# A change to a kernel

A Trainium2 kernel in raw Bass. Each change is traced through the code before it is run; then its result is given, and at the end why.

## The inputs

From the reference program:

~~~python
kernel_name = 'mk_seq_postln_d1_jaxref_r4_f91004'
_drawn_inputs = setup_inputs
def setup_inputs(seed: int=0):
    np.random.seed(seed)
    _w = jnp.asarray
    def _L0_attn_setup():
        import jax, jax.numpy as jnp
        import numpy as np
        B_SZ, L, D, N, R = (2, 512, 512, 128, 128)
        key = jax.random.key(seed)
        ks = jax.random.split(key, 8)
        s = lambda k, shape: jax.random.normal(k, shape, jnp.float32) * 0.02
        return {'x': jax.random.normal(ks[0], (B_SZ, L, D), jnp.float32), 'norm_w': jnp.ones((D,), jnp.float32), 'select_proj_w': s(ks[1], (D, D)), 'select_proj_b': jnp.zeros((D,), jnp.float32), 'select_gate': jnp.ones((D,), jnp.float32), 'x_proj_w': s(ks[2], (R + 2 * N, D)), 'dt_proj_w': s(ks[3], (D, R)), 'dt_proj_b': jnp.zeros((D,), jnp.float32), 'A_log': s(ks[4], (D, N)), 'D_param': jnp.ones((D,), jnp.float32), 'out_proj_w': s(ks[5], (D, D))}
    _L0_attn_in = _L0_attn_setup()
    def _L0_ffn_setup():
        import jax, jax.numpy as jnp
        import numpy as np
        DIM_IN = 512
        DIM_HIDDEN = 2048
        key = jax.random.key(seed)
        k_x, k_g, k_u, k_d = jax.random.split(key, 4)
        s_in = 1.0 / np.sqrt(DIM_IN)
        s_hid = 1.0 / np.sqrt(DIM_HIDDEN)
        x = jax.random.normal(k_x, (4, 512, DIM_IN), dtype=jnp.float32)
        w_gate = jax.random.uniform(k_g, (DIM_HIDDEN, DIM_IN), jnp.float32, -s_in, s_in)
        w_up = jax.random.uniform(k_u, (DIM_HIDDEN, DIM_IN), jnp.float32, -s_in, s_in)
        w_down = jax.random.uniform(k_d, (DIM_IN, DIM_HIDDEN), jnp.float32, -s_hid, s_hid)
        return {'x': x, 'w_gate': w_gate, 'w_up': w_up, 'w_down': w_down}
    _L0_ffn_in = _L0_ffn_setup()
    _d = {'L0_attn_x': _L0_attn_in['x'], 'L0_attn_norm_w': _L0_attn_in['norm_w'], 'L0_attn_select_proj_w': _L0_attn_in['select_proj_w'], 'L0_attn_select_proj_b': _L0_attn_in['select_proj_b'], 'L0_attn_select_gate': _L0_attn_in['select_gate'], 'L0_attn_x_proj_w': _L0_attn_in['x_proj_w'], 'L0_attn_dt_proj_w': _L0_attn_in['dt_proj_w'], 'L0_attn_dt_proj_b': _L0_attn_in['dt_proj_b'], 'L0_attn_A_log': _L0_attn_in['A_log'], 'L0_attn_D_param': _L0_attn_in['D_param'], 'L0_attn_out_proj_w': _L0_attn_in['out_proj_w'], 'L0_ffn_w_gate': _L0_ffn_in['w_gate'], 'L0_ffn_w_up': _L0_ffn_in['w_up'], 'L0_ffn_w_down': _L0_ffn_in['w_down']}
    _x0 = _d['L0_attn_x']
    _d['L0_attn_x'] = jax.random.normal(jax.random.fold_in(jax.random.key(seed), 1), (2, 1024, 512), dtype=_x0.dtype)
    del _x0
    return _d
def setup_inputs(seed=0):
    import zlib
    import numpy as np
    out = dict(_drawn_inputs(seed))
    spreads = {'L0_attn_norm_w': (1.0, 0.2),
     'L0_attn_select_proj_b': (0.0, 0.8),
     'L0_attn_select_gate': (1.0, 0.6),
     'L0_attn_dt_proj_b': (0.0, 0.8),
     'L0_attn_D_param': (1.0, 0.2)}
    factors = {'L0_attn_dt_proj_w': 8.0, 'L0_attn_A_log': 38.692}
    for name, (base, spread) in spreads.items():
        noise = np.random.default_rng([zlib.crc32(name.encode()), seed]).standard_normal(out[name].shape)
        drawn = base * np.exp(spread * noise) if base else spread * noise
        out[name] = jnp.asarray(drawn.astype(out[name].dtype))
    for name, factor in factors.items():
        out[name] = (out[name] * factor).astype(out[name].dtype)
    return out
~~~

## The kernel

This version passes the check below. Parts that the changes do not touch are left out, as marked.

~~~python
from contextlib import ExitStack
import concourse.bass as bass
from concourse import mybir
BATCH, SEQ, D, N, R, HID = 2, 1024, 512, 128, 128, 2048
P = 128
KB = D // P
TB = 128
CHUNKS = SEQ // TB
TC = BATCH * TB
TOK = BATCH * SEQ
HB = HID // P
XP = R + 2 * N
NV = 4
G = 4
GP = P // G
BS = 8
BLOCKS = SEQ // BS
PER_CHUNK = TB // BS
WIN = 2 * GP
WINDOWS = SEQ // WIN
H_RING = 6
U_RING = 5
E_RING = 4
CZ_RING = 3
W_RING = 2
WT = 2 * KB * P
TILES = HB + 2 * KB
SLOTS = 2
HB_RING = 4
TILES_14 = 3
TILES_IN_A = 8
P_SLOT = {2: 1, 5: 2, 8: 3}
EXP_SLOT = {0: 0, 3: 1, 6: 2, 9: 3}
EMPTIED_BY = {"ms": "root", "sel": "gate", "xp": "xpc", "dtp": "pre", "ut": "utc", "yt": "ymc", "outp": "ln1",
              "vt": "vtc", "gu": "act", "down": "dnc", "back": "ln2"}
PARTS = {"sel": 2, "outp": 2, "gu": 2, "down": 4}
AHEAD = ("ms", "sel", "xp", "dtp", "ut")
PIECES = ("xn", "xs", "c1", "c2", "c3", "c4", "xd", "ya", "gm", "gp")
GROUP = 2 * SLOTS
# ... lines 40 to 55 left out
LAST = CHUNKS - 1
UNITS = CHUNKS + 1
def halves(x):
    return (0, 1) if x < LAST else (x - LAST,)
def stages_behind(x):
    both, ws, wide = x < LAST, halves(x), int(x < LAST - 1)
# ... lines 62 to 67 left out
    for w in ws:
        yield from [("yt", w, 2 + wide), ("ymc", w, 2)]
        if x == UNITS - 1:
            for j in range(TILES_IN_A, HB):
                yield "tile", j, 0
        yield from [("outp", 2 * w, 3), ("outp", 2 * w + 1, 3 + wide), ("ln1", w, 2 * w if both else 4)]
    for w in ws:
        yield from [("vt", w, 3), ("vtc", w, 2)]
    first, second = (2, 2 + wide) if both else (0, 2)
# ... lines 77 to 107 left out
        first = stage in EMPTIED_BY and j % PARTS.get(stage, 1) == 0
# ... lines 109 to 134 left out
def build(nc, xT, x_rows, vecs, d_row, sel_wT, xproj_wT, dt_wT, out_wT, A_log, gu_w, down_w, out_rows):
    f32 = mybir.dt.float32
    ALU = mybir.AluOpType
    ACT = mybir.ActivationFunctionType
    ctx = ExitStack()
    with ctx:
        def sb(name, shape):
            return ctx.enter_context(nc.sbuf_tensor(name, shape, f32))
        def ps(name, shape):
            return ctx.enter_context(nc.psum_tensor(name, shape, f32))
        def sem(name):
            return ctx.enter_context(nc.semaphore(name))
        ident = sb("ident", [P, P])
        mean_mat = sb("mean_mat", [P, P])
        spread = sb("spread", [P, GP])
        one = sb("one", [P, 1])
# ... lines 151 to 158 left out
        A = sb("A", [P, KB, N])
# ... lines 160 to 162 left out
        w_out = sb("w_out", [P, KB, D])
        dt = [sb(f"dt{i}", [P, KB, TC]) for i in range(2)]
        BCt = [sb(f"BCt{i}", [P, 2, TC]) for i in range(2)]
        dexp = sb("dexp", [P, E_RING, BATCH * BS, GP])
        a = [sb(f"a{i}", [P, BATCH, BS, D]) for i in range(2)]
        u_bc = sb("u_bc", [P, U_RING, BATCH * D])
        h = sb("h", [P, H_RING, BATCH * D])
        cz = sb("cz", [P, GP * (CZ_RING * BATCH * BS + 1)])
        U = sb("U", [P, KB, TC])
        pre = sb("pre", [P, 2, TC])
        t_both = sb("t_both", [P, 2, 2, TC])
# ... lines 174 to 177 left out
        y_sb = sb("y_sb", [P, 2, D])
# ... lines 179 to 192 left out
        def x_tok(x, w):
            return flat_U[:, 0:D] if x == LAST else x_tok_all[:, w, :]
        def v(x, w):
            return flat_U[:, D:] if x == LAST else v_all[:, w, :]
        def ymodT(x, w):
            return w_dt[:, :] if x == LAST else ymodT_all[:, w, :]
        def squares(x):
            if x == LAST:
                return pre[:, :, :].rearrange("p k t -> p (k t)")
            return gated_all[:, KB:KB + 2, :, :].rearrange("p b w t -> p (b w t)")
        def vT(x):
            if x == LAST:
                return flat_xp[:, 0:D].rearrange("p (k t) -> p k t", k=KB)
            if x > LAST:
                return vT_all[:, :, 1, :]
            return vT_all[:, :, :, :].rearrange("p k w t -> p k (w t)")
        def vT_of(x, w):
            return vT_all[:, :, w, :] if x < LAST else vT(x)
        def hidden(x, blocks):
            if x == LAST:
                return flat_sel.rearrange("p (b t) -> p b t", b=HB)[:, blocks, :]
            if x > LAST:
                return gated_all[:, blocks, 1, :]
            return gated_all[:, :, :, :].rearrange("p b w t -> p b (w t)")[:, blocks, :]
        def columns_of(x):
            return P * len(halves(x))
        def tile_of(x, j):
            if x == LAST:
                return tiles_14[j % TILES_14]
            if x > LAST:
                flat = a[j // TILES_IN_A % 2][:, :, :, :].rearrange("p b t d -> p (b t d)")
                return flat[:, j % TILES_IN_A * WT:(j % TILES_IN_A + 1) * WT]
            return w_ring[:, (TILES * x + j) % W_RING, :]
        def loaded(x, j):
            if x == LAST:
                return d_w14[j % TILES_14], 16 * (j // TILES_14 + 1)
            if x > LAST:
                return d_w15[j % (2 * TILES_IN_A)], 16 * (j // (2 * TILES_IN_A) + 1)
            return d_w[(TILES * x + j) % W_RING], 16 * ((TILES * x + j) // W_RING + 1)
        def window_of(x, w):
            return 2 * min(x, LAST) + w
        banks = ps("banks", [P, 8, D])
        p_ps = banks[:, 0:G, :]
        m_ps = banks[:, G:G + BATCH, :]
        y_ps = banks[:, 6, :]
        work = banks[:, 7, :]
        u_scratch = nc.dram_tensor("u_scratch", [SEQ, BATCH, D], f32, kind="Internal").ap()
# ... lines 240 to 244 left out
        d_u = [sem(f"d_u{i}") for i in range(U_RING)]
        d_w = [sem(f"d_w{i}") for i in range(W_RING)]
        d_w14 = [sem(f"d_w14_{i}") for i in range(TILES_14)]
        d_w15 = [sem(f"d_w15_{i}") for i in range(2 * TILES_IN_A)]
        s_const, s_ident, s_zero, s_spread, s_gates, s_A = (
            sem(s) for s in ("s_const", "s_ident", "s_zero", "s_spread", "s_gates", "s_A"))
        s_work = sem("s_work")
        s_dexp, s_p, s_exp, s_cz, s_m, s_h, s_y, s_ycp = (
            sem(s) for s in ("s_dexp", "s_p", "s_exp", "s_cz", "s_m", "s_h", "s_y", "s_ycp"))
        s_sq, s_xw, s_ms, s_rms, s_xn, s_sel, s_mask, s_xs, s_xp, s_dtp = (
            sem(s) for s in ("s_sq", "s_xw", "s_ms", "s_rms", "s_xn", "s_sel", "s_mask", "s_xs", "s_xp", "s_dtp"))
        s_soft, s_relu, s_c1, s_c2, s_dt, s_u, s_ut = (
            sem(s) for s in ("s_soft", "s_relu", "s_c1", "s_c2", "s_dt", "s_u", "s_ut"))
# ... lines 258 to 274 left out
        first_scan = sum(1 for stage, x, _ in turns if stage in AHEAD and x == 0)
        def bank(stage, x, j):
            turn = turns[stage, x, j]
            if turn < first_scan:
                return banks_before[turn % len(banks_before)]
            if turn >= first_tail:
                return banks_behind[(turn - first_tail) % len(banks_behind)]
            return work
        def free(stage, x, j):
            turn = turns[stage, x, j]
            if turn < first_scan:
                return turn - len(banks_before) + 1
            if turn >= first_tail:
                return max(first_tail, turn - len(banks_behind) + 1)
            return turn
        def emptied(stage, x, j):
            return turns[stage, x, j] + 1
# ... lines 292 to 299 left out
            def x_window(x, w):
                if x == LAST:
                    e.wait_ge(s_ut, BATCH * CHUNKS)
                elif x:
                    e.wait_ge(s_outp, 2 * min(x, LAST) - 1 + w)
                e.dma_start(x_tok(x, w), x_rows[window_of(x, w)]).then_inc(d_xt[w], 16)
# ... lines 306 to 346 left out
        def piece_behind(e, x, stage, j):
# ... lines 348 to 363 left out
            elif stage == "gm":
                e.wait_ge(s_sg, 2 * (n + 1))
                e.tensor_tensor(pair, pair, sg[:, ring, 0:columns_of(x)], ALU.mult).then_inc(s_gm, 1)
            elif stage == "gp":
                e.wait_ge(s_gm, n + 1)
                e.tensor_tensor(pair, pair, up[:, ring, 0:columns_of(x)], ALU.mult).then_inc(s_gated, 1)
        def gpsimd(e):
            e.memset(ident[:, :], 0.0).then_inc(s_ident, 1)
            e.wait_ge(s_ident, 1)
            e.affine_select(out=ident[:, :], in_=ident[:, :], compare_op=ALU.not_equal, fill=1.0, base=0,
                            pattern=[[-1, P]], channel_multiplier=1).then_inc(s_ident, 1)
            e.memset(cz[:, :], 0.0).then_inc(s_zero, 1)
            e.memset(h[:, H_RING - 1, :], 0.0).then_inc(s_zero, 1)
            e.wait_ge(s_ident, 2)
            e.tensor_tensor(spread[:, :], ident[:, 0:GP], ident[:, GP:2 * GP], ALU.add).then_inc(s_spread, 1)
            for g in (2, 3):
                e.wait_ge(s_spread, g - 1)
                e.tensor_tensor(spread[:, :], spread[:, :], ident[:, g * GP:(g + 1) * GP], ALU.add
                                ).then_inc(s_spread, 1)
            e.wait_ge(s_spread, 3)
            def diagonals(k, blk):
                q = KB * blk + k
                if blk % PER_CHUNK == 0:
                    e.wait_ge(s_dt, 2 * (blk // PER_CHUNK) + k // 2 + 1)
                if q >= E_RING:
                    e.wait_ge(s_p, q - E_RING + 1)
                first = BS * (blk % PER_CHUNK)
                steps = dt[blk // PER_CHUNK % 2][:, k, :].rearrange("p (b t) -> p b t", b=BATCH)[:, :, first:first + BS]
                shape = [P, BATCH, BS, GP]
                e.tensor_tensor(dexp[:, q % E_RING, :, :].rearrange("p (b t) j -> p b t j", b=BATCH),
                                spread[:, :].unsqueeze(1).unsqueeze(1).to_broadcast(shape),
                                steps.unsqueeze(3).to_broadcast(shape), ALU.mult).then_inc(s_dexp, 1)
            for blk in range(2):
                for k in range(KB):
                    diagonals(k, blk)
            for t in range(SEQ):
                c, blk, s = t // TB, t // BS, t % BS
                if s % 2 == 0:
                    if blk + 2 < BLOCKS:
                        e.wait_ge(s_m, BATCH * (t + 1))
                        diagonals(s // 2, blk + 2)
                else:
                    for slot in range(SLOTS * (t % TB - 1), SLOTS * (t % TB + 1)):
                        for stage, x, j in plans[c].get(slot, ()):
                            if stage in PIECES:
                                e.wait_ge(s_m, BATCH * (t + 1))
                            piece_before(e, x, stage, j)
                            piece_behind(e, x, stage, j)
        def vector(e):
# ... lines 413 to 418 left out
            e.wait_ge(d_vec, 16)
            e.tensor_scalar(half_gate[:, :], sel_g, 0.5, None, ALU.mult).then_inc(s_gates, 1)
            e.wait_ge(s_gates, 1)
            e.tensor_tensor(half_gate_bias[:, :], half_gate[:, :], sel_b, ALU.mult).then_inc(s_gates, 1)
            for slot in sorted(plans[-1]):
                for stage, x, j in plans[-1][slot]:
                    piece_before(e, x, stage, j)
            e.wait_ge(s_work, first_scan)
            e.wait_ge(s_zero, 2)
            for t in range(SEQ):
                c, blk, s, tl = t // TB, t // BS, t % BS, t % TB
                if s == 0:
                    e.wait_ge(s_exp, KB * (blk + 1))
                for b in range(BATCH):
                    if t:
                        e.wait_ge(s_h, BATCH * (t - 1) + b + 1)
                    e.tensor_tensor(m_ps[:, b, :], a[blk % 2][:, b, s, :],
                                    h[:, (t - 1) % H_RING, b * D:(b + 1) * D], ALU.mult).then_inc(s_m, 1)
                e.wait_ge(d_u[t % U_RING], 16 * (t // U_RING + 1))
                if t >= H_RING:
                    e.wait_ge(s_y, t - H_RING + 1)
                if tl == 0:
                    e.wait_ge(s_work, emptied("xp", c, 0))
                for b in range(BATCH):
                    e.wait_ge(s_m, BATCH * t + b + 1)
                    part = slice(b * D, (b + 1) * D)
                    e.scalar_tensor_tensor(h[:, t % H_RING, part], u_bc[:, t % U_RING, part],
                                           BCt[c % 2][:, 0, b * TB + tl:b * TB + tl + 1], m_ps[:, b, :], ALU.mult, ALU.add
                                           ).then_inc(s_h, 1)
            for slot in sorted(plans[CHUNKS]):
                for stage, x, j in plans[CHUNKS][slot]:
                    piece_behind(e, x, stage, j)
        def scalar(e):
            def log_table():
                e.preload_act_table_set("natural_log_exp_and_others")
            def before(x, stage, j):
                T = dt[x % 2]
# ... lines 456 to 461 left out
                elif stage == "sq":
                    e.wait_ge(d_x, 16 * (x + 1))
                    if x >= 2:
                        e.wait_ge(s_dexp, KB * PER_CHUNK * (x - 1))
                        e.wait_ge(s_u, 2 * (x - 1))
                    e.activation(T[:, :, :], U[:, :, :], ACT.Square).then_inc(s_sq, 1)
                    e.wait_ge(s_sq, x + 1)
                    if x == 0:
                        e.wait_ge(d_vec, 16)
                    for k in range(KB):
                        e.activation(U[:, k, :], U[:, k, :], ACT.Copy, scale=norm_w[:, k:k + 1]).then_inc(s_xw, 1)
                elif stage == "root":
                    log_table()
# ... lines 475 to 477 left out
                    else:
                        e.wait_ge(s_dtp, 2 * x)
                    e.activation(rstd[:, :], bank("ms", x, 0)[:, 0:TC], ACT.Ln, bias=eps_rms[:, :]).then_inc(s_work, 1)
                    e.wait_ge(s_work, emptied("ms", x, 0))
                    e.activation(rstd[:, :], rstd[:, :], ACT.Exp, scale=-0.5).then_inc(s_rms, 1)
                elif stage == "gate":
                    e.wait_ge(s_sel, 2 * x + j + 1)
                    if x == 0 and j == 0:
                        e.wait_ge(s_gates, 2)
                    for k in (2 * j, 2 * j + 1):
                        last = e.activation(T[:, k, :], bank("sel", x, j)[:, k % 2 * TC:(k % 2 + 1) * TC], ACT.Tanh,
                                            bias=half_gate_bias[:, k:k + 1], scale=half_gate[:, k:k + 1])
                    last.then_inc(s_work, 1)
                elif stage == "mask":
                    e.wait_ge(s_work, emptied("sel", x, j))
                    e.activation(T[:, both, :], T[:, both, :], ACT.Identity, bias=half[:, :], scale=0.5
                                 ).then_inc(s_mask, 1)
                elif stage == "xpc":
                    e.wait_ge(s_xp, 3 * x + j + 1)
                    if j < 2:
                        if x >= 2:
                            e.wait_ge(*((s_cz, PER_CHUNK * (x - 1)) if j else (s_h, BATCH * TB * (x - 1))))
                        dst = BCt[x % 2][:, j, :]
                    else:
                        e.wait_ge(s_xn, 2 * (x + 1))
                        dst = xp_out[:, :]
                    e.activation(dst, bank("xp", x, j)[:, 0:TC], ACT.Copy).then_inc(s_work, 1)
                elif stage == "pre":
                    e.wait_ge(s_dtp, 2 * x + j + 1)
                    if 2 * x + j:
                        e.wait_ge(s_dt, 2 * x + j)
                    for i in range(2):
                        last = e.activation(pre[:, i, :], bank("dtp", x, j)[:, i * TC:(i + 1) * TC], ACT.Identity,
                                            bias=dt_b[:, 2 * j + i:2 * j + i + 1])
                    last.then_inc(s_work, 1)
                elif stage == "soft":
                    n = 5 * (2 * x + j)
                    log_table()
                    e.wait_ge(s_work, emptied("dtp", x, j))
                    if 2 * x + j:
                        e.wait_ge(s_c2, 2 * x + j)
# ... lines 519 to 538 left out
            def layer_norm(src, turn, x, w, n):
# ... lines 540 to 553 left out
                e.activation(rows, rows, ACT.Copy, scale=stat[:, 4:5]).then_inc(s_ln, 1)
            def place_free(x, j, ahead):
                gone = j - ahead
                if gone < HB:
                    e.wait_ge(s_gu, HB * x + gone + 1)
                else:
                    e.wait_ge(s_down, 4 * KB * x + 2 * (gone - HB) + 2)
            def behind(x, stage, j):
                if stage == "tile":
# ... lines 563 to 567 left out
                    elif x == LAST:
                        if j == 0:
                            e.wait_ge(s_xp, 3 * CHUNKS)
                        elif j == 1:
                            e.wait_ge(s_dexp, KB * PER_CHUNK * LAST)
                            e.wait_ge(s_u, 2 * LAST)
                        elif j == 2:
                            e.wait_ge(d_us, 16 * BATCH * CHUNKS)
                        else:
                            place_free(x, j, TILES_14)
                    elif j < TILES_IN_A:
                        e.wait_ge(s_m, BATCH * (SEQ - BS))
                    elif j < 2 * TILES_IN_A:
                        e.wait_ge(s_m, BATCH * SEQ)
                    else:
                        place_free(x, j, 2 * TILES_IN_A)
                    src = gu_w[j] if j < HB else down_w[(j - HB) // 2, (j - HB) % 2]
                    e.dma_start(tile_of(x, j), src).then_inc(loaded(x, j)[0], 16)
                elif stage == "ymc":
                    e.wait_ge(s_yt, window_of(x, j) + 1)
                    if x == LAST:
                        e.wait_ge(s_dtp, 2 * CHUNKS)
                    elif x and j == halves(x)[0]:
                        e.wait_ge(s_down, 4 * KB * min(x, LAST))
                    e.activation(ymodT(x, j), bank("yt", x, j), ACT.Copy).then_inc(s_work, 1)
                elif stage == "ln1":
                    e.wait_ge(s_outp, window_of(x, j) + 1)
                    if x == LAST:
                        e.wait_ge(s_dt, 2 * CHUNKS)
                    layer_norm(bank("outp", x, j), emptied("outp", x, j), x, j, norms[stage, x, j])
                elif stage == "vtc":
# ... lines 599 to 605 left out
                elif stage == "act":
# ... lines 607 to 612 left out
                    if x == LAST and j == 0:
                        e.wait_ge(s_sel, 2 * CHUNKS)
                    e.activation(gate, src[:, 0:cols], ACT.Tanh, scale=0.5).then_inc(s_th, 1)
                    e.activation(hidden(x, j), src[:, 0:cols], ACT.Copy)
                    e.activation(up[:, ring, 0:cols], src[:, TC:TC + cols], ACT.Copy).then_inc(s_work, 1)
                    e.wait_ge(s_th, n + 1)
                    e.activation(gate, gate, ACT.Identity, bias=half[:, :], scale=0.5).then_inc(s_sg, 1)
                elif stage == "dnc":
                    e.wait_ge(s_down, 4 * (KB * x + j + 1))
                    e.activation(vT(x)[:, j, :], bank("down", x, j)[:, 0:columns_of(x)], ACT.Copy).then_inc(s_work, 1)
                elif stage == "ln2":
                    e.wait_ge(s_back, window_of(x, j) + 1)
                    layer_norm(bank("back", x, j), emptied("back", x, j), x, j, norms[stage, x, j])
                    e.wait_ge(s_ln, 6 * (norms[stage, x, j] + 1))
                    e.dma_start(out_rows[window_of(x, j)], v(x, j)).then_inc(d_out[j], 16)
            def columns(blk):
                c, first = blk // PER_CHUNK, BS * (blk % PER_CHUNK)
                if blk % PER_CHUNK == 0:
                    e.wait_ge(s_work, emptied("xp", c, 0))
                if blk >= CZ_RING:
                    e.wait_ge(s_y, BS * (blk - CZ_RING + 1))
                width = GP * BATCH * BS
                start = GP - 1 + width * (blk % CZ_RING)
                e.activation(cz[:, start:start + width].rearrange("p (b t z) -> p b t z", b=BATCH, z=GP)[:, :, :, 0],
                             BCt[c % 2][:, 1, :].rearrange("p (b t) -> p b t", b=BATCH)[:, :, first:first + BS], ACT.Copy
                             ).then_inc(s_cz, 1)
            def exponents(blk, k, src):
                e.wait_ge(s_p, KB * blk + k + 1)
                if blk >= 2:
                    e.wait_ge(s_m, BATCH * BS * (blk - 1))
                dst = a[blk % 2][:, :, :, k * P:(k + 1) * P].rearrange("p b t (g j) -> p g (b t) j", g=G)
                e.activation(dst, src.rearrange("p g (r j) -> p g r j", j=GP), ACT.Exp, scale=-1.0
                             ).then_inc(s_exp, 1)
            def window(w):
                e.wait_ge(s_y, WIN * (w + 1))
                if w >= 2:
                    e.wait_ge(s_ya, w - 1)
                e.activation(y_sb[:, w % 2, :], y_ps, ACT.Copy).then_inc(s_ycp, 1)
            log_table()
            for slot in sorted(plans[-1]):
                for stage, x, j in plans[-1][slot]:
                    before(x, stage, j)
                    if stage == "x_in":
                        e.wait_ge(d_alog, 16)
                        e.activation(A[:, :, :], A[:, :, :], ACT.Exp).then_inc(s_A, 1)
            e.wait_ge(s_zero, 1)
            columns(0)
            columns(1)
            for k in range(KB):
                exponents(0, k, (p_ps, banks[:, G:, :])[k % 2])
            for t in range(SEQ):
                c, blk, s = t // TB, t // BS, t % BS
                if t >= WIN and t % WIN == 2:
                    window(t // WIN - 1)
                if s == 5 and blk + 2 < BLOCKS:
                    columns(blk + 2)
                if t == SEQ - BS + 2:
                    for j in range(TILES_IN_A):
                        behind(LAST + 1, "tile", j)
                for i in range(SLOTS):
                    if SLOTS * s + i in EXP_SLOT and blk + 1 < BLOCKS:
                        exponents(blk + 1, EXP_SLOT[SLOTS * s + i], p_ps)
                    for stage, x, j in plans[c].get(SLOTS * (t % TB) + i, ()):
                        behind(x, stage, j)
                        before(x, stage, j)
# ... lines 678 to 681 left out
        def tensor(e):
            def product(dst, pairs):
                for i, (w, x) in enumerate(pairs):
                    last = e.matmul(dst, w, x, start=i == 0, stop=i == len(pairs) - 1)
                return last
            def take(stage, x, j):
                count = free(stage, x, j)
                if count > 0:
                    e.wait_ge(s_work, count)
                return bank(stage, x, j)
            def before(x, stage, j):
                T = dt[x % 2]
                if stage == "ms":
                    dst = take(stage, x, j)
                    if x == 0:
                        e.wait_ge(s_const, 6)
                    e.wait_ge(s_sq, x + 1)
                    product(dst[:, 0:TC], [(mean_mat[:, :], T[:, k, :]) for k in range(KB)]).then_inc(s_ms, 1)
                elif stage == "sel":
                    dst = (bank if j % 2 else take)(stage, x, j // 2)
                    if x == 0 and j == 0:
                        e.wait_ge(d_wsel, 16)
                    e.wait_ge(s_xn, 2 * (x + 1))
                    last = product(dst[:, j % 2 * TC:(j % 2 + 1) * TC],
                                   [(w_sel[:, k, j * P:(j + 1) * P], U[:, k, :]) for k in range(KB)])
                    if j % 2:
                        last.then_inc(s_sel, 1)
                elif stage == "xp":
                    dst = take(stage, x, j)
                    if x == 0 and j == 0:
                        e.wait_ge(d_wxp, 16)
                    e.wait_ge(s_xs, 2 * (x + 1))
                    m = (1, 2, 0)[j]
                    product(dst[:, 0:TC], [(w_xp[:, k, m * P:(m + 1) * P], U[:, k, :]) for k in range(KB)]
                            ).then_inc(s_xp, 1)
                elif stage == "dtp":
                    dst = take(stage, x, j)
                    if x == 0 and j == 0:
                        e.wait_ge(d_wdt, 16)
                    e.wait_ge(s_work, emptied("xp", x, 2))
                    for i in range(2):
                        m = 2 * j + i
                        last = e.matmul(dst[:, i * TC:(i + 1) * TC], w_dt[:, m * P:(m + 1) * P], xp_out[:, :], start=True,
                                        stop=True)
                    last.then_inc(s_dtp, 1)
                elif stage == "ut":
                    dst = take(stage, x, j)
                    if x == 0 and j == 0:
                        e.wait_ge(s_ident, 2)
                    e.wait_ge(s_u, 2 * (x + 1))
                    for k in range(KB):
                        last = e.matmul(dst[:, k * P:(k + 1) * P], U[:, k, j * TB:(j + 1) * TB], ident[:, :], start=True,
                                        stop=True)
                    last.then_inc(s_ut, 1)
            def behind(x, stage, j):
                cols = columns_of(x)
                if stage == "yt":
                    dst = take(stage, x, j)
                    e.wait_ge(s_ya, window_of(x, j) + 1)
                    for k in range(KB):
                        last = e.matmul(dst[:, k * P:(k + 1) * P], v(x, j)[:, k * P:(k + 1) * P], ident[:, :], start=True,
                                        stop=True)
                    last.then_inc(s_yt, 1)
                elif stage == "outp":
                    w, second = j // 2, j % 2
                    dst = (bank if second else take)(stage, x, w)
                    if x == 0 and j == 0:
                        e.wait_ge(d_wout, 16)
                    e.wait_ge(s_work, emptied("yt", x, w))
                    if second:
                        e.wait_ge(d_xt[w], 16 * (min(x, LAST) + 1))
# ... lines 753 to 776 left out
                elif stage == "down":
# ... lines 778 to 780 left out
                    if sub == 0:
                        e.wait_ge(*loaded(x, HB + 2 * m + part))
                    for i in range(HB // 4):
                        hb = part * (HB // 2) + sub * (HB // 4) + i
                        if m == 0:
                            e.wait_ge(s_gated, HB // 2 * x + hb // 2 + 1)
                        last = e.matmul(dst, tile[:, sub * (HB // 4) + i, :], hidden(x, hb), start=hb == 0,
                                        stop=hb == HB - 1)
                    last.then_inc(s_down, 1)
                elif stage == "back":
                    dst = take(stage, x, j)
                    e.wait_ge(s_work, emptied("down", x, KB - 1))
                    e.matmul(dst, ident[:, :], v(x, j), start=True, stop=False)
                    first = P * halves(x).index(j)
                    for k in range(KB):
                        last = e.matmul(dst[:, k * P:(k + 1) * P], vT(x)[:, k, first:first + P], ident[:, :], start=False,
                                        stop=k == KB - 1)
                    last.then_inc(s_back, 1)
            def exponents(blk, k, dst):
                q = KB * blk + k
                if q >= 2:
                    e.wait_ge(s_exp, q - (1 if blk == 0 else 0))
                e.wait_ge(s_dexp, q + 1)
                for g in range(G):
                    rows = slice(g * GP, (g + 1) * GP)
                    last = e.matmul(dst[:, g, :], A[rows, k, :], dexp[rows, q % E_RING, :, :].rearrange("p r j -> p (r j)"),
                                    start=True, stop=True)
                last.then_inc(s_p, 1)
            def y_row(t):
                blk, i = t // BS, t % WIN // 2
                if t % WIN == 0 and t:
                    e.wait_ge(s_ycp, t // WIN)
                e.wait_ge(s_cz, blk + 1)
                e.wait_ge(s_h, BATCH * (t + 1))
                for b in range(BATCH):
                    entry = (blk % CZ_RING * BATCH + b) * BS + t % BS
                    first = GP * entry + GP - 1 - i
                    group = 2 * (t % 2) + b
                    last = e.matmul(y_ps[group * GP:(group + 1) * GP, :], cz[:, first:first + GP],
                                    h[:, t % H_RING, b * D:(b + 1) * D], start=i == 0, stop=i == GP - 1)
                last.then_inc(s_y, 1)
            for slot in sorted(plans[-1]):
                for stage, x, j in plans[-1][slot]:
                    before(x, stage, j)
            e.wait_ge(s_A, 1)
            for k in range(KB):
                if k == 1:
                    e.wait_ge(s_work, first_scan)
                exponents(0, k, (p_ps, banks[:, G:, :])[k % 2])
            exponents(1, 0, p_ps)
            for t in range(SEQ):
                c, blk, s = t // TB, t // BS, t % BS
                for i in range(SLOTS):
                    if SLOTS * s + i in P_SLOT and blk + 1 < BLOCKS:
                        exponents(blk + 1, P_SLOT[SLOTS * s + i], p_ps)
                    if SLOTS * s + i == SLOTS * BS - 1 and blk + 2 < BLOCKS:
                        exponents(blk + 2, 0, p_ps)
                    if i == 0 and t % 2 == 0 and t:
                        y_row(t - 2)
                        y_row(t - 1)
                    for stage, x, j in plans[c].get(SLOTS * (t % TB) + i, ()):
                        behind(x, stage, j)
                        before(x, stage, j)
            y_row(SEQ - 2)
            y_row(SEQ - 1)
            e.wait_ge(s_exp, KB * BLOCKS)
            for slot in sorted(plans[CHUNKS]):
                for stage, x, j in plans[CHUNKS][slot]:
                    behind(x, stage, j)
# ... lines 850 to 855 left out
def kernel(L0_attn_x, L0_attn_norm_w, L0_attn_select_proj_w, L0_attn_select_proj_b, L0_attn_select_gate,
# ... lines 857 to 861 left out
    def T(w):
        return np.ascontiguousarray(np.asarray(w).T)
# ... lines 864 to 884 left out
    args = [nc.dram_tensor(k, a.shape, mybir.dt.from_np(a.dtype), kind="ExternalInput").ap()
            for k, a in arrays.items()]
    out = nc.dram_tensor("out_rows", (WINDOWS, P, D), mybir.dt.float32, kind="ExternalOutput").ap()
    build(nc, *args, out)
    r = run_bass_kernel_spmd(nc, [arrays], core_ids=[0])
    rows = r.results[0]["out_rows"].reshape(WINDOWS, 2, BATCH, GP, D).transpose(2, 0, 3, 1, 4)
    return np.ascontiguousarray(rows).reshape(BATCH, SEQ, D)
~~~

## The check

Each version is built for the chip and then run in the instruction-level simulator with its race detector on. The run must end, and the outputs must be finite and agree with the reference within bounds. A version can fail by a data race, a semaphore race, a deadlock, NaN or inf, wrong values, a read of memory that it has not written, or a refusal by the build. The simulator fills memory that was never written with NaN and refuses most reads of bytes that still belong to an earlier tile.

## Change 1, to the kernel above

~~~diff
--- before.py
+++ after.py
@@ -13,9 +13,14 @@
 NV = 4
 G = 4
 GP = P // G
-BS = 8
+BS = 4
+PAIR = 2
+COLS = BATCH * BS * GP
 BLOCKS = SEQ // BS
+TILES_P = KB // PAIR * BLOCKS
 PER_CHUNK = TB // BS
+A_RING = 4
+CS = 8
 WIN = 2 * GP
 WINDOWS = SEQ // WIN
 H_RING = 6
@@ -28,9 +33,12 @@
 SLOTS = 2
 HB_RING = 4
 TILES_14 = 3
-TILES_IN_A = 8
-P_SLOT = {2: 1, 5: 2, 8: 3}
-EXP_SLOT = {0: 0, 3: 1, 6: 2, 9: 3}
+TILES_IN_A = 16
+def exp_slot(q):
+    return max(4 * q - 8 * (A_RING - 1), 2 * (q - 2))
+EXP_AT = {exp_slot(q): q for q in range(2, TILES_P)}
+P_AT = {exp_slot(q) - (2 if exp_slot(q) > 2 * (q - 2) else 0): q for q in range(2, TILES_P)}
+DEXP_AHEAD = 8
 EMPTIED_BY = {"ms": "root", "sel": "gate", "xp": "xpc", "dtp": "pre", "ut": "utc", "yt": "ymc", "outp": "ln1",
               "vt": "vtc", "gu": "act", "down": "dnc", "back": "ln2"}
 PARTS = {"sel": 2, "outp": 2, "gu": 2, "down": 4}
@@ -68,7 +76,7 @@
     for w in ws:
         yield from [("yt", w, 2 + wide), ("ymc", w, 2)]
         if x == UNITS - 1:
-            for j in range(TILES_IN_A, HB):
+            for j in range(TILES_IN_A - TILES_IN_A // A_RING, HB):
                 yield "tile", j, 0
         yield from [("outp", 2 * w, 3), ("outp", 2 * w + 1, 3 + wide), ("ln1", w, 2 * w if both else 4)]
     for w in ws:
@@ -163,11 +171,11 @@
         w_out = sb("w_out", [P, KB, D])
         dt = [sb(f"dt{i}", [P, KB, TC]) for i in range(2)]
         BCt = [sb(f"BCt{i}", [P, 2, TC]) for i in range(2)]
-        dexp = sb("dexp", [P, E_RING, BATCH * BS, GP])
-        a = [sb(f"a{i}", [P, BATCH, BS, D]) for i in range(2)]
+        dexp = sb("dexp", [P, E_RING, PAIR * BATCH, BS, GP])
+        a = sb("a", [P, A_RING, BATCH, BS, D])
         u_bc = sb("u_bc", [P, U_RING, BATCH * D])
         h = sb("h", [P, H_RING, BATCH * D])
-        cz = sb("cz", [P, GP * (CZ_RING * BATCH * BS + 1)])
+        cz = sb("cz", [P, GP * (CZ_RING * BATCH * CS + 1)])
         U = sb("U", [P, KB, TC])
         pre = sb("pre", [P, 2, TC])
         t_both = sb("t_both", [P, 2, 2, TC])
@@ -220,14 +228,14 @@
             if x == LAST:
                 return tiles_14[j % TILES_14]
             if x > LAST:
-                flat = a[j // TILES_IN_A % 2][:, :, :, :].rearrange("p b t d -> p (b t d)")
+                flat = a[:, :, :, :, :].rearrange("p i b t d -> p (i b t d)")
                 return flat[:, j % TILES_IN_A * WT:(j % TILES_IN_A + 1) * WT]
             return w_ring[:, (TILES * x + j) % W_RING, :]
         def loaded(x, j):
             if x == LAST:
                 return d_w14[j % TILES_14], 16 * (j // TILES_14 + 1)
             if x > LAST:
-                return d_w15[j % (2 * TILES_IN_A)], 16 * (j // (2 * TILES_IN_A) + 1)
+                return d_w15[j % TILES_IN_A], 16 * (j // TILES_IN_A + 1)
             return d_w[(TILES * x + j) % W_RING], 16 * ((TILES * x + j) // W_RING + 1)
         def window_of(x, w):
             return 2 * min(x, LAST) + w
@@ -245,7 +253,7 @@
         d_u = [sem(f"d_u{i}") for i in range(U_RING)]
         d_w = [sem(f"d_w{i}") for i in range(W_RING)]
         d_w14 = [sem(f"d_w14_{i}") for i in range(TILES_14)]
-        d_w15 = [sem(f"d_w15_{i}") for i in range(2 * TILES_IN_A)]
+        d_w15 = [sem(f"d_w15_{i}") for i in range(TILES_IN_A)]
         s_const, s_ident, s_zero, s_spread, s_gates, s_A = (
             sem(s) for s in ("s_const", "s_ident", "s_zero", "s_spread", "s_gates", "s_A"))
         s_work = sem("s_work")
@@ -381,27 +389,27 @@
                 e.tensor_tensor(spread[:, :], spread[:, :], ident[:, g * GP:(g + 1) * GP], ALU.add
                                 ).then_inc(s_spread, 1)
             e.wait_ge(s_spread, 3)
-            def diagonals(k, blk):
-                q = KB * blk + k
+            def diagonals(q):
+                blk, half_d = q // 2, q % 2
+                c, first = blk // PER_CHUNK, BS * (blk % PER_CHUNK)
                 if blk % PER_CHUNK == 0:
-                    e.wait_ge(s_dt, 2 * (blk // PER_CHUNK) + k // 2 + 1)
+                    e.wait_ge(s_dt, 2 * c + half_d + 1)
                 if q >= E_RING:
                     e.wait_ge(s_p, q - E_RING + 1)
-                first = BS * (blk % PER_CHUNK)
-                steps = dt[blk // PER_CHUNK % 2][:, k, :].rearrange("p (b t) -> p b t", b=BATCH)[:, :, first:first + BS]
-                shape = [P, BATCH, BS, GP]
-                e.tensor_tensor(dexp[:, q % E_RING, :, :].rearrange("p (b t) j -> p b t j", b=BATCH),
+                by_step = dt[c % 2][:, PAIR * half_d:PAIR * (half_d + 1), :].rearrange("p k (b t) -> p (k b) t", b=BATCH)
+                shape = [P, PAIR * BATCH, BS, GP]
+                e.tensor_tensor(dexp[:, q % E_RING, :, :, :],
                                 spread[:, :].unsqueeze(1).unsqueeze(1).to_broadcast(shape),
-                                steps.unsqueeze(3).to_broadcast(shape), ALU.mult).then_inc(s_dexp, 1)
-            for blk in range(2):
-                for k in range(KB):
-                    diagonals(k, blk)
+                                by_step[:, :, first:first + BS].unsqueeze(3).to_broadcast(shape), ALU.mult
+                                ).then_inc(s_dexp, 1)
+            for q in range(DEXP_AHEAD):
+                diagonals(q)
             for t in range(SEQ):
-                c, blk, s = t // TB, t // BS, t % BS
-                if s % 2 == 0:
-                    if blk + 2 < BLOCKS:
+                c = t // TB
+                if t % 2 == 0:
+                    if t // 2 + DEXP_AHEAD < TILES_P:
                         e.wait_ge(s_m, BATCH * (t + 1))
-                        diagonals(s // 2, blk + 2)
+                        diagonals(t // 2 + DEXP_AHEAD)
                 else:
                     for slot in range(SLOTS * (t % TB - 1), SLOTS * (t % TB + 1)):
                         for stage, x, j in plans[c].get(slot, ()):
@@ -428,11 +436,11 @@
             for t in range(SEQ):
                 c, blk, s, tl = t // TB, t // BS, t % BS, t % TB
                 if s == 0:
-                    e.wait_ge(s_exp, KB * (blk + 1))
+                    e.wait_ge(s_exp, 2 * (blk + 1))
                 for b in range(BATCH):
                     if t:
                         e.wait_ge(s_h, BATCH * (t - 1) + b + 1)
-                    e.tensor_tensor(m_ps[:, b, :], a[blk % 2][:, b, s, :],
+                    e.tensor_tensor(m_ps[:, b, :], a[:, blk % A_RING, b, s, :],
                                     h[:, (t - 1) % H_RING, b * D:(b + 1) * D], ALU.mult).then_inc(s_m, 1)
                 e.wait_ge(d_u[t % U_RING], 16 * (t // U_RING + 1))
                 if t >= H_RING:
@@ -462,7 +470,7 @@
                 elif stage == "sq":
                     e.wait_ge(d_x, 16 * (x + 1))
                     if x >= 2:
-                        e.wait_ge(s_dexp, KB * PER_CHUNK * (x - 1))
+                        e.wait_ge(s_dexp, 2 * PER_CHUNK * (x - 1))
                         e.wait_ge(s_u, 2 * (x - 1))
                     e.activation(T[:, :, :], U[:, :, :], ACT.Square).then_inc(s_sq, 1)
                     e.wait_ge(s_sq, x + 1)
@@ -496,7 +504,7 @@
                     e.wait_ge(s_xp, 3 * x + j + 1)
                     if j < 2:
                         if x >= 2:
-                            e.wait_ge(*((s_cz, PER_CHUNK * (x - 1)) if j else (s_h, BATCH * TB * (x - 1))))
+                            e.wait_ge(*((s_cz, TB // CS * (x - 1)) if j else (s_h, BATCH * TB * (x - 1))))
                         dst = BCt[x % 2][:, j, :]
                     else:
                         e.wait_ge(s_xn, 2 * (x + 1))
@@ -569,18 +577,16 @@
                         if j == 0:
                             e.wait_ge(s_xp, 3 * CHUNKS)
                         elif j == 1:
-                            e.wait_ge(s_dexp, KB * PER_CHUNK * LAST)
+                            e.wait_ge(s_dexp, 2 * PER_CHUNK * LAST)
                             e.wait_ge(s_u, 2 * LAST)
                         elif j == 2:
                             e.wait_ge(d_us, 16 * BATCH * CHUNKS)
                         else:
                             place_free(x, j, TILES_14)
                     elif j < TILES_IN_A:
-                        e.wait_ge(s_m, BATCH * (SEQ - BS))
-                    elif j < 2 * TILES_IN_A:
-                        e.wait_ge(s_m, BATCH * SEQ)
+                        e.wait_ge(s_m, BATCH * BS * (BLOCKS - A_RING + j // (TILES_IN_A // A_RING) + 1))
                     else:
-                        place_free(x, j, 2 * TILES_IN_A)
+                        place_free(x, j, TILES_IN_A)
                     src = gu_w[j] if j < HB else down_w[(j - HB) // 2, (j - HB) % 2]
                     e.dma_start(tile_of(x, j), src).then_inc(loaded(x, j)[0], 16)
                 elif stage == "ymc":
@@ -626,28 +632,33 @@
                     e.wait_ge(s_ln, 6 * (norms[stage, x, j] + 1))
                     e.dma_start(out_rows[window_of(x, j)], v(x, j)).then_inc(d_out[j], 16)
             def columns(blk):
-                c, first = blk // PER_CHUNK, BS * (blk % PER_CHUNK)
-                if blk % PER_CHUNK == 0:
+                c, first = CS * blk // TB, CS * blk % TB
+                if first == 0:
                     e.wait_ge(s_work, emptied("xp", c, 0))
                 if blk >= CZ_RING:
-                    e.wait_ge(s_y, BS * (blk - CZ_RING + 1))
-                width = GP * BATCH * BS
+                    e.wait_ge(s_y, CS * (blk - CZ_RING + 1))
+                width = GP * BATCH * CS
                 start = GP - 1 + width * (blk % CZ_RING)
                 e.activation(cz[:, start:start + width].rearrange("p (b t z) -> p b t z", b=BATCH, z=GP)[:, :, :, 0],
-                             BCt[c % 2][:, 1, :].rearrange("p (b t) -> p b t", b=BATCH)[:, :, first:first + BS], ACT.Copy
+                             BCt[c % 2][:, 1, :].rearrange("p (b t) -> p b t", b=BATCH)[:, :, first:first + CS], ACT.Copy
                              ).then_inc(s_cz, 1)
-            def exponents(blk, k, src):
-                e.wait_ge(s_p, KB * blk + k + 1)
-                if blk >= 2:
-                    e.wait_ge(s_m, BATCH * BS * (blk - 1))
-                dst = a[blk % 2][:, :, :, k * P:(k + 1) * P].rearrange("p b t (g j) -> p g (b t) j", g=G)
-                e.activation(dst, src.rearrange("p g (r j) -> p g r j", j=GP), ACT.Exp, scale=-1.0
-                             ).then_inc(s_exp, 1)
+            def exponents(q, src):
+                blk = q // 2
+                e.wait_ge(s_p, q + 1)
+                if blk >= A_RING:
+                    e.wait_ge(s_m, BATCH * BS * (blk - A_RING + 1))
+                dst = a[:, blk % A_RING, :, :, q % 2 * PAIR * P:(q % 2 + 1) * PAIR * P]
+                e.activation(dst.rearrange("p b t (x j) -> p x (b t) j", j=GP),
+                             src.rearrange("p g (i r j) -> p (g i) r j", i=PAIR, j=GP), ACT.Exp, scale=-1.0).then_inc(s_exp, 1)
             def window(w):
                 e.wait_ge(s_y, WIN * (w + 1))
                 if w >= 2:
                     e.wait_ge(s_ya, w - 1)
-                e.activation(y_sb[:, w % 2, :], y_ps, ACT.Copy).then_inc(s_ycp, 1)
+                for half_d in range(2):
+                    part = slice(half_d * PAIR * P, (half_d + 1) * PAIR * P)
+                    last = e.activation(y_sb[:, w % 2, part].rearrange("p (i g j) -> p g i j", i=PAIR, g=G),
+                                        y_ps[:, part].rearrange("p (g i j) -> p g i j", i=PAIR, g=G), ACT.Copy)
+                last.then_inc(s_ycp, 1)
             log_table()
             for slot in sorted(plans[-1]):
                 for stage, x, j in plans[-1][slot]:
@@ -658,20 +669,21 @@
             e.wait_ge(s_zero, 1)
             columns(0)
             columns(1)
-            for k in range(KB):
-                exponents(0, k, (p_ps, banks[:, G:, :])[k % 2])
+            for q in range(2):
+                exponents(q, (p_ps, banks[:, G:, :])[q])
             for t in range(SEQ):
-                c, blk, s = t // TB, t // BS, t % BS
+                c = t // TB
                 if t >= WIN and t % WIN == 2:
                     window(t // WIN - 1)
-                if s == 5 and blk + 2 < BLOCKS:
-                    columns(blk + 2)
-                if t == SEQ - BS + 2:
-                    for j in range(TILES_IN_A):
-                        behind(LAST + 1, "tile", j)
+                if t % CS == 5 and t // CS + 2 < SEQ // CS:
+                    columns(t // CS + 2)
+                if t % BS == 1 and t > SEQ - BS * A_RING + BS:
+                    gone = t // BS - (BLOCKS - A_RING) - 1
+                    for j in range(TILES_IN_A // A_RING):
+                        behind(LAST + 1, "tile", gone * (TILES_IN_A // A_RING) + j)
                 for i in range(SLOTS):
-                    if SLOTS * s + i in EXP_SLOT and blk + 1 < BLOCKS:
-                        exponents(blk + 1, EXP_SLOT[SLOTS * s + i], p_ps)
+                    if SLOTS * t + i in EXP_AT:
+                        exponents(EXP_AT[SLOTS * t + i], p_ps)
                     for stage, x, j in plans[c].get(SLOTS * (t % TB) + i, ()):
                         behind(x, stage, j)
                         before(x, stage, j)
@@ -729,9 +741,10 @@
                     if x == 0 and j == 0:
                         e.wait_ge(s_ident, 2)
                     e.wait_ge(s_u, 2 * (x + 1))
+                    by_group = dst.rearrange("p (h g i j) -> p h i g j", h=2, g=G, i=PAIR)
                     for k in range(KB):
-                        last = e.matmul(dst[:, k * P:(k + 1) * P], U[:, k, j * TB:(j + 1) * TB], ident[:, :], start=True,
-                                        stop=True)
+                        last = e.matmul(by_group[:, k // PAIR, k % PAIR, :, :], U[:, k, j * TB:(j + 1) * TB], ident[:, :],
+                                        start=True, stop=True)
                     last.then_inc(s_ut, 1)
             def behind(x, stage, j):
                 cols = columns_of(x)
@@ -796,24 +809,25 @@
                         last = e.matmul(dst[:, k * P:(k + 1) * P], vT(x)[:, k, first:first + P], ident[:, :], start=False,
                                         stop=k == KB - 1)
                     last.then_inc(s_back, 1)
-            def exponents(blk, k, dst):
-                q = KB * blk + k
+            def exponents(q, dst):
                 if q >= 2:
-                    e.wait_ge(s_exp, q - (1 if blk == 0 else 0))
+                    e.wait_ge(s_exp, q if q > 2 else 1)
                 e.wait_ge(s_dexp, q + 1)
-                for g in range(G):
-                    rows = slice(g * GP, (g + 1) * GP)
-                    last = e.matmul(dst[:, g, :], A[rows, k, :], dexp[rows, q % E_RING, :, :].rearrange("p r j -> p (r j)"),
-                                    start=True, stop=True)
+                for i in range(PAIR):
+                    for g in range(G):
+                        rows = slice(g * GP, (g + 1) * GP)
+                        lays = dexp[rows, q % E_RING, BATCH * i:BATCH * (i + 1), :, :].rearrange("p b t j -> p (b t j)")
+                        last = e.matmul(dst[:, g, i * COLS:(i + 1) * COLS], A[rows, q % 2 * PAIR + i, :], lays, start=True,
+                                        stop=True)
                 last.then_inc(s_p, 1)
             def y_row(t):
-                blk, i = t // BS, t % WIN // 2
+                blk, i = t // CS, t % WIN // 2
                 if t % WIN == 0 and t:
                     e.wait_ge(s_ycp, t // WIN)
                 e.wait_ge(s_cz, blk + 1)
                 e.wait_ge(s_h, BATCH * (t + 1))
                 for b in range(BATCH):
-                    entry = (blk % CZ_RING * BATCH + b) * BS + t % BS
+                    entry = (blk % CZ_RING * BATCH + b) * CS + t % CS
                     first = GP * entry + GP - 1 - i
                     group = 2 * (t % 2) + b
                     last = e.matmul(y_ps[group * GP:(group + 1) * GP, :], cz[:, first:first + GP],
@@ -823,18 +837,14 @@
                 for stage, x, j in plans[-1][slot]:
                     before(x, stage, j)
             e.wait_ge(s_A, 1)
-            for k in range(KB):
-                if k == 1:
-                    e.wait_ge(s_work, first_scan)
-                exponents(0, k, (p_ps, banks[:, G:, :])[k % 2])
-            exponents(1, 0, p_ps)
+            exponents(0, p_ps)
+            e.wait_ge(s_work, first_scan)
+            exponents(1, banks[:, G:, :])
             for t in range(SEQ):
-                c, blk, s = t // TB, t // BS, t % BS
+                c = t // TB
                 for i in range(SLOTS):
-                    if SLOTS * s + i in P_SLOT and blk + 1 < BLOCKS:
-                        exponents(blk + 1, P_SLOT[SLOTS * s + i], p_ps)
-                    if SLOTS * s + i == SLOTS * BS - 1 and blk + 2 < BLOCKS:
-                        exponents(blk + 2, 0, p_ps)
+                    if SLOTS * t + i in P_AT:
+                        exponents(P_AT[SLOTS * t + i], p_ps)
                     if i == 0 and t % 2 == 0 and t:
                         y_row(t - 2)
                         y_row(t - 1)
@@ -843,7 +853,7 @@
                         before(x, stage, j)
             y_row(SEQ - 2)
             y_row(SEQ - 1)
-            e.wait_ge(s_exp, KB * BLOCKS)
+            e.wait_ge(s_exp, TILES_P)
             for slot in sorted(plans[CHUNKS]):
                 for stage, x, j in plans[CHUNKS][slot]:
                     behind(x, stage, j)
~~~

### Trace

1. The diff, hunk by hunk.
   - Constants: `BS` becomes 4. `COLS`=256, `BLOCKS`=256, `TILES_P`=512, `PER_CHUNK`=32, `A_RING`=4 and `CS`=8 follow.
   - Slots: `EXP_AT`, `P_AT` and `DEXP_AHEAD` replace the slot tables, and `TILES_IN_A`=16.
   - Tail list: the tail yields tiles 12..15.
   - Buffers: `dexp` and `a` are reshaped, and `cz` is sized by `CS`. `tile_of`, `loaded` and `d_w15` follow.
   - GpSimd: `diagonals(q)` makes two k at once.
   - Vector: the wait becomes `2 * (blk + 1)`, and `a` is read by ring slot.
   - Scalar: the waits on `s_dexp` and `s_cz`, the tile waits, `columns`, `exponents`, `window` and the loop change.
   - Tensor: `ut` writes permuted columns. `exponents`, `y_row`, the prelude and the loop change.

2. Space. `dexp` was 4·16·32 = 2048 floats and is 4·4·4·32 = 2048. `a` was 2·(2·8·512) = 16384 and is 4·2·4·512 = 16384. `cz` keeps its eight steps through `CS`. Nothing grows.

3. The product tile. `by_step` merges (k b): the k step is 256 and the b step 128, so it is one dim of 4. The output shape is [128,4,4,32]. The matmul reads `dexp[rows, q % E_RING, BATCH * i:BATCH * (i + 1), :, :]`, 256 contiguous values, into `dst[:, g, i*256:(i+1)*256]`. Each half fits in bank g. Does the second `start=True` in a bank spoil the first half? The Trainium skill's PSUM page says first_mm clears bits, not data, and nothing accumulates here. Do different row tiles share a bank? Row tile g always writes bank g, so no two row tiles meet.

4. Order of channels. Bank g, half i, column (b t j) holds channel (2h+i)·128+g·32+j. `exponents` views the source as (g i) r j = [8,8,32] and the destination as x (b t) j = [8,8,32], so in `a` that channel sits at h·256+g·64+i·32+j. `u` must match: `by_group[:, k // PAIR, k % PAIR, :, :]` puts U's channel (g j) of k at the same column. `h` and `y_ps` inherit this order. `window` reads (g i j) and writes (i g j) in each half, so `y_sb` is back in natural order. Whether `ya` or `xd` reads `u` directly lies in left-out lines.

5. Is the strided matmul output legal? It is [128,4,32], 128 elements, in one bank, against a 128-column moving operand. Every step counts along the partition. The Trainium skill does not say whether a builder wants equal ranks; element counts agree.

6. Slot tables. `exp_slot`: q=2→0, 3→2, 9→14, 10→16, 11→20, 12→24, 511→2020. `P_AT`: q=2→0, 9→14, 10→16, 11→18, 12→22, 511→2018. No key repeats, and all lie below 2048.

7. Prelude. Tensor q=0 fills banks 0-3. After `s_work` reaches `first_scan`, q=1 fills banks 4-7. At slot 0, q=2 waits `s_exp`≥1, so q=0 has been read from `p_ps`. q=3 waits 3 at slot 2.
   Can something overwrite banks 4-7 before scalar q=1 reads them? `m_ps` is written after `s_exp`≥2. `y_ps` waits on `s_h`, which comes after that. `work` is taken through `s_work`. Tensor passes slot 2 only with `s_exp`≥3, so only a tensor stage in slots 0-1 would be exposed. The first such stage for x=1 is `ms`, which waits `s_sq`≥2. Scalar raises that in its loop, after q=1 in the same strict FIFO. The placing itself is in the left-out timetable.

8. Start of GpSimd. It makes q=0..7; q=4 waits `s_p`≥1 and q=7 waits 4. Tensor q=3 now runs inside the loop at slot 2 and needs `s_dexp`≥4 and `s_exp`≥3, both supplied by work already issued (scalar q=2 at slot 0). At t=0, `diagonals(8)` waits `s_p`≥5, which is tensor q=4 at slot 4. That needs `s_exp`≥4, from scalar q=3 at slot 2. No cycle appears.

9. Steady state, q≥11. Diagonals run at t=2q-16, tensor at slot 4q-26, scalar at slot 4q-24. For q=40: diagonals at t=64, P at t=67, Exp at t=68. P waits `s_exp`≥40; Exp 39 is at t=66. Exp 40 (blk 20) waits `s_m`≥8·17=136, that is steps through 67, the end of block 16, which held ring slot 0. Vector wants it at t=80. Diagonals 40 wait `s_p`≥37, and P 36 is at t=59. Earlier GpSimd pieces cover slots below 4q-32, before tensor's slot. Vector's `s_y`≥t-5 needs rows that tensor issues at t-5 or t-4, whose tiles need only earlier steps.

10. Chunk edge. The second half's diagonals, q=64c+1, run at t=128c-14 and wait `s_dt`≥2c+2; formerly the first such wait came at 128c-12. Could the piece that raises `s_dt` sit later on GpSimd's own list? It would have to fall in slots 228..231 of the chunk. `s_u`, `ut`, `utc` and the scratch round trip must all follow it before the next chunk, which makes that unlikely; the timetable is left out, so this stays open.

11. Reuse of `dt`. `sq` waits `s_dexp`≥64(x-1), all diagonals of chunks 0..x-2; the last is made at t=128(x-1)-18, before that chunk starts. The tile wait 64·7 agrees too.

12. `columns` and `y_row` use `CS`, with 16 increments per chunk, matching `TB // CS * (x - 1)`. `s_cz`≥t//8+1 is met as before.

13. Tail tiles. The condition fires at t=1013, 1017 and 1021, with `gone`=0,1,2, giving tiles 0..11; the list adds 12..15. Tile j lies in ring slot j//4, last used by block 252+j//4 (252%4=0), and waits `s_m`≥8·(253+j//4): 2024 for tile 0, 2048 for tile 12. Exp 511 is at t=1010, before them in scalar order. Tiles 16..23 use `place_free(x, j, 16)`, the old distance, and `d_w15` keeps 16 semaphores. Left-out stage lines that might name `TILES_IN_A` cannot be checked.

14. `window` issues two copies and increments on the second; ScalarE is strict FIFO, so the count covers both. Operands are partition plus three dims. The final `s_exp` wait is 512, the number of scalar increments.

15. Weighing. No printed line gives a race, a cycle or a misplaced channel. The riskiest new access is the `a` ring write, closed by `e.wait_ge(s_m, BATCH * BS * (blk - A_RING + 1))`. The permutation is undone by `window`. What remains is the earlier `s_dt` wait, the rank of the `ut` output, and hidden users of the order. A pass is forecast.

Verdict before the run: it passes the check (chance of passing: 75 in 100).

### Result

The version passed the check. It also gave the right result on a Trainium2 chip.

## Why change 1 passed

A near version failed with a data race:

~~~text
PsumBankConflict: PSUM bank conflict (core 0): PE WRITE(banks) and the earlier PE WRITE(banks) both use PSUM bank 0, partitions 0-31, and nothing orders them: the earlier instruction is PE instruction #45 and engine PE is only synchronized with PE instructions through #36. PSUM collision: two Tensor Engine matmuls from different row tiles (stationary operands at SBUF partitions 0 and 32, tiling mode 32x128) write the same PSUM bank quadrant (partitions 0-127 and 0-127) without ordering. The PE array runs different row tiles of one tiling mode concurrently; on trn2 this is NRT error 1004 (PSUM_COLLISION) at 4 or more fp32 columns per matmul and silently wrong sums at 1-2 columns.
[cut]
~~~

From that version to this one:

~~~diff
--- before.py
+++ after.py
@@ -650,10 +650,14 @@
                 dst = a[:, blk % A_RING, :, :, q % 2 * PAIR * P:(q % 2 + 1) * PAIR * P]
                 e.activation(dst.rearrange("p b t (x j) -> p x (b t) j", j=GP),
-                             src.rearrange("p g (x r j) -> p (g x) r j", x=2, j=GP), ACT.Exp, scale=-1.0).then_inc(s_exp, 1)
+                             src.rearrange("p g (i r j) -> p (g i) r j", i=PAIR, j=GP), ACT.Exp, scale=-1.0).then_inc(s_exp, 1)
             def window(w):
                 e.wait_ge(s_y, WIN * (w + 1))
                 if w >= 2:
                     e.wait_ge(s_ya, w - 1)
-                e.activation(y_sb[:, w % 2, :], y_ps, ACT.Copy).then_inc(s_ycp, 1)
+                for half_d in range(2):
+                    part = slice(half_d * PAIR * P, (half_d + 1) * PAIR * P)
+                    last = e.activation(y_sb[:, w % 2, part].rearrange("p (i g j) -> p g i j", i=PAIR, g=G),
+                                        y_ps[:, part].rearrange("p (g i j) -> p g i j", i=PAIR, g=G), ACT.Copy)
+                last.then_inc(s_ycp, 1)
             log_table()
             for slot in sorted(plans[-1]):
@@ -738,7 +742,8 @@
                         e.wait_ge(s_ident, 2)
                     e.wait_ge(s_u, 2 * (x + 1))
+                    by_group = dst.rearrange("p (h g i j) -> p h i g j", h=2, g=G, i=PAIR)
                     for k in range(KB):
-                        last = e.matmul(dst[:, k * P:(k + 1) * P], U[:, k, j * TB:(j + 1) * TB], ident[:, :], start=True,
-                                        stop=True)
+                        last = e.matmul(by_group[:, k // PAIR, k % PAIR, :, :], U[:, k, j * TB:(j + 1) * TB], ident[:, :],
+                                        start=True, stop=True)
                     last.then_inc(s_ut, 1)
             def behind(x, stage, j):
@@ -809,11 +814,9 @@
                     e.wait_ge(s_exp, q if q > 2 else 1)
                 e.wait_ge(s_dexp, q + 1)
-                flat = dst.rearrange("p g j -> p (g j)")
-                for wave in range(PAIR):
-                    for i, g in ((0, wave), (0, wave + 2), (1, 1 - wave), (1, 3 - wave)):
+                for i in range(PAIR):
+                    for g in range(G):
                         rows = slice(g * GP, (g + 1) * GP)
                         lays = dexp[rows, q % E_RING, BATCH * i:BATCH * (i + 1), :, :].rearrange("p b t j -> p (b t j)")
-                        place = COLS * (G * i + g)
-                        last = e.matmul(flat[:, place:place + COLS], A[rows, q % 2 * PAIR + i, :], lays, start=True,
+                        last = e.matmul(dst[:, g, i * COLS:(i + 1) * COLS], A[rows, q % 2 * PAIR + i, :], lays, start=True,
                                         stop=True)
                 last.then_inc(s_p, 1)
~~~

The near version broke at the product into PSUM in `exponents`. Its stationary operand `A[rows, ...]` starts at partition 0, 32, 64 or 96, so each `g` is a different row tile. `dst[:, g, i * COLS:(i + 1) * COLS]` makes a bank depend on `g` alone: both 256-column halves of a bank come from one row tile.

The near version used `place = COLS * (G * i + g)`, so the bank offset was (4i+g)//2. Bank 0 took (i=0, g=0) in the first wave and (i=0, g=1) in the second. Those are the stationary starts 0 and 32 in the message; this is likely the reported pair. Splitting into waves added no wait, and the message says PE was synchronized only through #36.

The rule is in the message and on the Trainium skill's PSUM page: different row tiles of one tiling mode may not write one bank × quadrant at the same time, and software must order them. The kernel before the change wrote `dst[:, g, :]`, one row tile per bank.

Bank ownership by `g` costs channel order: channels land as (h g i j). `src.rearrange("p g (i r j) -> p (g i) r j", ...)` reads them, `by_group` gives `u` the same order, and `window` restores the natural order. The chip result was also right.

The trace in hindsight. Step 3 decided it by asking whether row tiles share a bank. One false detail there: "Row tile g always writes bank g". For q=1, `dst` is `banks[:, G:, :]`, so the bank is 4+g; the separation still holds. Step 4's channel order recounts correctly. Steps 7 and 10 rested on the left-out timetable, and step 10's "unlikely" was a guess. Step 4's users of `u`, step 5's operand rank and step 13's unseen uses of `TILES_IN_A` were also open; the pass settles these for the inputs and schedule run.

To carry over. When row-tiled matmuls are repacked so that several outputs share a PSUM bank, list (row tile, bank) for every matmul and check that unordered writes to one bank come from one row tile. Then follow any resulting column permutation through every operand up to the copy that undoes it.
